# A change to a kernel

A Trainium2 kernel in Tile for eight cores. Each change is traced through the code before it is run; then its result is given, and at the end why.

## The inputs

From the reference program:

~~~python
kernel_name = 'mk_seq_postln_d1_jaxref_r4_f234b4'
~~~

The reference program's inputs, by name, type and shape, before any split over the cores:

~~~text
L0_attn_x: bfloat16 [16, 1024, 256]
L0_attn_W_in: bfloat16 [1024, 256]
L0_attn_b_in: bfloat16 [1024]
L0_attn_W_conv: bfloat16 [512, 1, 4]
L0_attn_b_conv: bfloat16 [512]
L0_attn_W_x: bfloat16 [544, 512]
L0_attn_b_x: bfloat16 [544]
L0_attn_W_out: bfloat16 [256, 512]
L0_attn_b_out: bfloat16 [256]
L0_attn_A_log: bfloat16 [512, 16]
L0_attn_D: bfloat16 [512]
L0_ffn_cn_w1: bfloat16 [256, 256]
L0_ffn_cn_b1: bfloat16 [256]
L0_ffn_cn_w2: bfloat16 [256, 128]
L0_ffn_cn_b2: bfloat16 [128]
L0_ffn_cn_w3: bfloat16 [128, 64]
L0_ffn_cn_b3: bfloat16 [64]
L0_ffn_cn_w4: bfloat16 [64, 1]
L0_ffn_cn_b4: bfloat16 [1]
L0_ffn_gc_w1: bfloat16 [256, 128]
L0_ffn_gc_b1: bfloat16 [128]
L0_ffn_gc_w2: bfloat16 [128, 64]
L0_ffn_gc_b2: bfloat16 [64]
L0_ffn_gc_w3: bfloat16 [64, 1]
L0_ffn_gc_b3: bfloat16 [1]
L0_ffn_adaptive_range: bfloat16 [1]
~~~

## The kernel

This version passes the check below. Parts that the changes do not touch are left out, as marked.

~~~python
from contextlib import contextmanager
import concourse.bass as bass
from concourse import mybir
from concourse.alu_op_type import AluOpType as ALU
from concourse.kernels.custom_comms.mesh import tile_mesh_allgather_device
from concourse.libnrt import PhysicalAddress, get_dma_mask_from_physical, logical_to_physical_core_id
from concourse.masks import make_identity
AF = mybir.ActivationFunctionType
F32, BF = mybir.dt.float32, mybir.dt.bfloat16
MANUAL = {mybir.EngineType.Activation, mybir.EngineType.PE, mybir.EngineType.DVE, mybir.EngineType.Pool}
GROUPS = [list(range(8))]
L, NH = 1024, 512
EPS = 1e-5
BASE = 0.1
LN_EXP = "natural_log_exp_and_others"
POOL_LAG = 3.9
PE_SPARE = 1.1
def input_shard_spec():
    return {"L0_attn_x": (("core_a", "core_b", "hbm"), None, None)}
def kernel(tc, ins, outs):
    nc = tc.nc
    with (
# ... lines 23 to 25 left out
        tc.tile_pool(name="dram", bufs=1, space=bass.MemoryType.DRAM) as dp,
# ... lines 27 to 33 left out
    def __init__(self, eng, dur, prio, after, fn, bank=False):
        self.eng, self.dur, self.prio, self.after, self.fn, self.bank = eng, dur, prio, after, fn, bank
        self.start = self.end = self.user = self.slot = None
class Plan:
    def __init__(self, banks):
        self.busy, self.held = {}, [[] for _ in range(banks)]
    def fit(self, eng, t, dur):
        for a, b in self.busy.get(eng, []):
            if t + dur <= a + 1e-9:
                break
            t = max(t, b)
        return t
# ... lines 46 to 77 left out
def in_order(ops, banks):
# ... lines 79 to 87 left out
    while queue:
# ... lines 89 to 96 left out
        if not queue[c]:
            del queue[c]
    return sorted(ops, key=lambda op: op.start)
class Kernel:
    def __init__(self, tc, ins, out, cp, sp, wp, dp, psB, psY, psM):
        self.tc, self.nc, self.ins, self.out = tc, tc.nc, ins, out
        self.cp, self.sp, self.wp, self.dp = cp, sp, wp, dp
        self.psB, self.psY, self.psM = psB, psY, psM
        self.wide = True
        self.flip = 0
    def bank(self):
        if self.wide:
            self.flip += 1
            if self.flip % 2:
                return self.psB.tile([128, L], F32, name="b", tag="b")[:, 0:NH]
        return self.psM.tile([128, NH], F32, name="m", tag="m")[:]
    def pm(self, p=128, w=NH):
        return self.bank()[:p, :w]
    def pt(self):
        if self.wide:
            self.flip += 1
            if self.flip % 2:
                return self.psB.tile([128, 2 * L], BF, name="bt", tag="b")[:, 0:L]
        return self.psM.tile([128, L], BF, name="mt", tag="m")[:]
    def ln_exp(self):
        self.nc.scalar.preload_act_table_set(LN_EXP)
    def I(self, k):
        return self.ins["L0_attn_" + k] if ("L0_attn_" + k) in self.ins else self.ins["L0_ffn_" + k]
    def load(self):
        nc, cp, sp, I = self.nc, self.cp, self.sp, self.I
        x, W = I("x"), I("W_in")
        self.xn = [[sp.tile([128, 4, 256], BF, name="xn", tag="yg", bufs=5) for _ in range(2)] for _ in range(2)]
        self.wnat = sp.tile([128, 8, 256], BF, name="wnat", tag="x1", bufs=1)
        ld = lambda q, o, i: q.dma_start(out=o, in_=i)
        blk = lambda a: a.rearrange("(b p) f -> p b f", p=128)
        S, A, G = nc.sync, nc.scalar, nc.gpsimd
        self.wconv = cp.tile([128, 4, 4], BF, name="wconv")
        self.browA = cp.tile([16, 128], BF, name="browA")
        self.browB = cp.tile([16, 128], BF, name="browB")
        self.wxn = sp.tile([128, 4, 512], BF, name="wxn", tag="st", bufs=1)
        self.wxn2 = self.wp.tile([32, 512], BF, name="wxn2", tag="u", bufs=2)
        self.alog = cp.tile([128, 4, 16], BF, name="alog")
        self.bB = cp.tile([1, 16], BF, name="bB")
        self.bC = cp.tile([16, 1], BF, name="bC")
# ... lines 141 to 153 left out
        self.bc_at = {"b_in": 0, "b_conv": 8, "b_x": 12}
        nc.vector.memset(self.browB[:], 0.0)
        r = 0
        for name, n in (("D", 4), ("b_out", 2), ("cn_b1", 2), ("cn_b2", 1), ("gc_b1", 1)):
# ... lines 158 to 167 left out
        self.won = sp.tile([128, 2, 512], BF, name="won", tag="yg", bufs=5)
        ld(S, self.won[:], blk(I("W_out")[:, :]))
        self.w1 = cp.tile([128, 2, 256], BF, name="w1")
        ld(S, self.w1[:], blk(I("cn_w1")[:, :]))
        self.b1r = cp.tile([128, 128], BF, name="b1r")
        G.memset(self.b1r[:], 0.0)
        ld(S, self.b1r[0:2, :], row(I("cn_b1")[:]))
        self.w2 = cp.tile([128, 2, 128], BF, name="w2")
        ld(S, self.w2[:], blk(I("cn_w2")[:, :]))
        self.w3 = cp.tile([128, 128], BF, name="w3")
        G.memset(self.w3[:, 64:128], 0.0)
        ld(S, self.w3[:, 0:64], I("cn_w3")[:, :])
        self.w4 = cp.tile([64, 2], BF, name="w4")
        ld(S, self.w4[:, 0:1], I("cn_w4")[:, :])
        ld(S, self.w4[:, 1:2], I("gc_w3")[:, :])
        self.g1 = cp.tile([128, 2, 128], BF, name="g1")
        ld(S, self.g1[:], blk(I("gc_w1")[:, :]))
        self.g2 = cp.tile([128, 64], BF, name="g2")
        ld(S, self.g2[:], I("gc_w2")[:, :])
        self.scal = cp.tile([128, 3], BF, name="scal")
        for i, k in enumerate(("cn_b4", "gc_b3", "adaptive_range")):
            ld(S, self.scal[:, i:i + 1], I(k)[None, :].to_broadcast([128, 1]))
    def setup_early(self):
        nc, cp = self.nc, self.cp
        self.ident = cp.tile([128, 128], BF, name="ident")
        make_identity(nc, self.ident[:])
        self.xT = []
        for s in range(2):
            self.xT.append(cp.tile([128, 2, L], BF, name=f"xT{s}"))
        self.wi = cp.tile([128, 2, 512], BF, name="wi")
        self.wr = cp.tile([128, 2, 512], BF, name="wr")
        self.wx = cp.tile([128, 4, 544], BF, name="wx")
        self.wo = cp.tile([128, 4, 256], BF, name="wo")
        self.bcol = cp.tile([128, 32], F32, name="bcol")
        self.one1 = cp.tile([1, 128], BF, name="one1")
        nc.vector.memset(self.one1[:], 1.0)
        self.eps = cp.tile([128, 1], F32, name="eps")
        nc.vector.memset(self.eps[:], EPS)
        self.carry = cp.tile([128, 64], F32, name="carry")
    def copy(self, eng, out, in_):
        if eng is self.nc.scalar:
            eng.activation(out, in_, AF.Copy)
        else:
            eng.tensor_copy(out, in_)
    def make_bcol(self, src, at):
        p = self.pt()
        self.nc.tensor.transpose(p[:, 0:16], src[:], self.ident[:16, :16])
        self.nc.vector.tensor_copy(self.bcol[:, at:at + 16], p[:, 0:16])
    def bc(self, name, i=0, p=128):
        c = self.bc_at[name] + i
        return self.bcol[:p, c:c + 1]
    def make_xT(self, s, h, eng):
        nc = self.nc
        def issue():
            p = self.pt()
            for k in range(2):
                for b in range(4):
                    c = k * NH + b * 128
                    nc.tensor.transpose(p[:, c:c + 128], self.xn[s][h][:, b, k * 128:(k + 1) * 128], self.ident[:])
            return p
        self.mm(issue, lambda p: self.copy(eng, self.xT[s][:, :, h * NH:(h + 1) * NH], p.rearrange("p (k t) -> p k t", k=2)), pe=0.53)
    def setup_w(self, dst, b0, eng):
        nc = self.nc
        p = self.pt()
        for k in range(2):
            for d in range(4):
                c = k * 512 + d * 128
                nc.tensor.transpose(p[:, c:c + 128], self.wnat[:, b0 + d, k * 128:(k + 1) * 128], self.ident[:])
        self.copy(eng, dst[:].rearrange("p a b -> p (a b)"), p)
    def setup_conv(self, d):
        nc = self.nc
        if d == 0:
            self.dgw = self.cp.tile([128, 4, 4, 128], BF, name="dgw")
        for tap in range(4):
            (nc.vector if d < 3 else nc.gpsimd).tensor_scalar(out=self.dgw[:, d, tap, :], in0=self.ident[:], scalar1=self.wconv[:, d, tap:tap + 1], scalar2=None, op0=ALU.mult)
    def setup_wx2(self, eng):
        nc = self.nc
        p = self.pt()
        for k in range(4):
            nc.tensor.transpose(p[:, k * 32:(k + 1) * 32], self.wxn2[:, k * 128:(k + 1) * 128], self.ident[:32, :32])
        self.copy(eng, self.wx[:, :, 512:544], p[:, 0:128].rearrange("p (a b) -> p a b", a=4))
    def setup_wx_first(self, eng):
        nc = self.nc
        p = self.pt()
        for k in range(4):
            nc.tensor.transpose(p[:, k * 128:(k + 1) * 128], self.wxn[:, 0, k * 128:(k + 1) * 128], self.ident[:])
        self.copy(eng, self.wx[:, :, 0:128], p[:, 0:512].rearrange("p (a b) -> p a b", a=4))
    def setup_wx_rest(self, eng):
        nc = self.nc
        for k2 in range(2):
            p = self.pt()
            for j in range(2):
                for o in range(1, 4):
                    c = j * 384 + (o - 1) * 128
                    nc.tensor.transpose(p[:, c:c + 128], self.wxn[:, o, (2 * k2 + j) * 128:(2 * k2 + j + 1) * 128], self.ident[:])
            self.copy(eng, self.wx[:, 2 * k2:2 * k2 + 2, 128:512], p[:, 0:768].rearrange("p (a b) -> p a b", a=2))
    def setup_A(self):
        nc, cp = self.nc, self.cp
        ea = cp.tile([128, 64], F32, name="ea")
        nc.scalar.activation(ea[:], self.alog[:].rearrange("p a b -> p (a b)"), AF.Exp)
        self.negA = cp.tile([128, 64], F32, name="negA")
        nc.gpsimd.tensor_scalar(out=self.negA[:], in0=ea[:], scalar1=-1.0, scalar2=None, op0=ALU.mult)
    def setup_D(self):
        nc = self.nc
        self.dD = self.cp.tile([128, 4, 128], BF, name="dD")
        for d in range(4):
            nc.vector.tensor_scalar(out=self.dD[:, d, :], in0=self.ident[:], scalar1=self.bc("D", d), scalar2=None, op0=ALU.mult)
    def setup_consts(self):
        nc, cp = self.nc, self.cp
        V = nc.gpsimd
        self.cm = cp.tile([128, 2, 256], BF, name="cm")
        V.memset(self.cm[:], -1.0 / 256)
        for k in range(2):
            V.tensor_scalar(out=self.cm[:, k, k * 128:(k + 1) * 128], in0=self.ident[:], scalar1=-1.0 / 256, scalar2=None, op0=ALU.add)
        self.ones = cp.tile([128, 128], BF, name="ones")
        V.memset(self.ones[:], 1.0 / 256)
        self.sg = cp.tile([128, 4], F32, name="sg")
        V.memset(self.sg[0:64, 0:1], 1.0)
        V.memset(self.sg[64:128, 0:1], -1.0)
    def setup_late(self):
        nc, cp = self.nc, self.cp
        V = nc.gpsimd
        self.t_pool += 1.6
        bo = cp.tile([128, 2], BF, name="bo")
        b0 = self.bc_at["b_out"]
        V.tensor_copy(bo[:], self.bcol[:, b0:b0 + 2])
        self.w4r = cp.tile([128, 128], BF, name="w4r")
        V.memset(self.w4r[:], 0.0)
        self.g3r = cp.tile([64, 128], BF, name="g3r")
        V.tensor_copy(self.w4r[0:64, :], self.w4[:, 0:1].to_broadcast([64, 128]))
        V.tensor_copy(self.g3r[:], self.w4[:, 1:2].to_broadcast([64, 128]))
        self.hb = cp.tile([128, 2], F32, name="hb")
        V.tensor_scalar(out=self.hb[:], in0=self.scal[:, 0:2], scalar1=0.5, scalar2=None, op0=ALU.mult)
        ar = cp.tile([128, 1], F32, name="ar")
        V.tensor_copy(ar[:], self.scal[:, 2:3])
        for i, c in ((1, 0.3), (2, 0.7)):
            V.tensor_scalar(out=self.sg[:, i:i + 1], in0=self.sg[:, 0:1], scalar1=ar[:], scalar2=c, op0=ALU.mult, op1=ALU.mult)
        V.tensor_scalar(out=self.sg[:, 3:4], in0=self.sg[:, 0:1], scalar1=BASE, scalar2=None, op0=ALU.mult)
        yield "next"
        yield "next"
        self.boc = cp.tile([128, 2], F32, name="boc")
        def wout(d2):
            p = self.pm()
            for j in range(2):
                d = 2 * d2 + j
                for k in range(2):
                    nc.tensor.matmul(p[:, j * 256:(j + 1) * 256], self.won[:, k, d * 128:(d + 1) * 128], self.cm[:, k, :], start=(k == 0), stop=(k == 1))
            return p
        def bout():
            p = self.pm(128, 2)
            for m in range(2):
                for k in range(2):
                    nc.tensor.matmul(p[:, m:m + 1], self.cm[:, k, m * 128:(m + 1) * 128], bo[:, k:k + 1], start=(k == 0), stop=(k == 1))
            return p
        for d2 in range(2):
            self.mm(lambda: wout(d2), lambda p, d2=d2: self.copy(nc.scalar, self.wo[:, 2 * d2:2 * d2 + 2, :].rearrange("p a b -> p (a b)"), p))
            yield 0.6
        self.mm(bout, lambda p: self.copy(nc.scalar, self.boc[:], p), pe=0.1)
        yield 0.2
    def start_seq(self, s):
# ... lines 328 to 332 left out
        for j in range(2):
            t = sp.tile([128, 2, L + 4], BF, name="xp", tag="o", bufs=2)
# ... lines 335 to 337 left out
        self.bt[s] = sp.tile([128, 8, 16], BF, name="bt", tag="bt", bufs=2)
        self.cd[s] = self.dp.tile([16, L], BF, name=f"cd{s}")
        self.dg[s] = [None] * 16
    def need(self, lst, d, tag, dt=BF):
        if lst[d] is None:
            lst[d] = self.sp.tile([128, L], dt, name=tag, tag=tag, bufs=5)
        return lst[d]
    def mm(self, issue, evac, pe=1.05):
        self.pe += pe
        if self.direct:
            evac(issue())
            return
        if len(self.pending) == 2:
            self.pending.pop(0)()
        p = issue()
        self.pending.append(lambda: evac(p))
    def drain(self):
        while self.pending:
            self.pending.pop(0)()
    def pro_xp(self, s, d, h, eng):
        nc, t = self.nc, h * NH
        def issue():
            p = self.pm()
            for k in range(2):
                nc.tensor.matmul(p, self.wi[:, k, d * 128:(d + 1) * 128], self.xT[s][:, k, t:t + NH], start=(k == 0), stop=(k == 1))
            return p
        def evac(p):
            o = self.xp[s][d][:, 3 + t:3 + t + NH]
            if eng is nc.scalar:
                eng.activation(o, p, AF.Identity, bias=self.bc("b_in", d))
            else:
                eng.tensor_scalar(out=o, in0=p, scalar1=self.bc("b_in", d), scalar2=None, op0=ALU.add)
        self.mm(issue, evac, pe=0.52)
    def pro_xi(self, s, d, h, fn):
        nc, t = self.nc, h * NH
        xi = self.need(self.xi[s], d, "xi")
        def issue():
            p = self.pm()
            for tap in range(4):
                nc.tensor.matmul(p, self.dgw[:, d, tap, :], self.xp[s][d][:, t + tap:t + tap + NH], start=(tap == 0), stop=(tap == 3))
            return p
        self.mm(issue, lambda p: nc.scalar.activation(xi[:, t:t + NH], p, fn, bias=self.bc("b_conv", d)))
    def pro_res(self, s, d, h, fn=AF.Identity):
        nc, t = self.nc, h * NH
        o = self.need(self.sres[s], d, "sres")
        def issue():
            p = self.pm()
            for k in range(2):
                nc.tensor.matmul(p, self.wr[:, k, d * 128:(d + 1) * 128], self.xT[s][:, k, t:t + NH], start=(k == 0), stop=(k == 1))
            return p
        self.mm(issue, lambda p: nc.scalar.activation(o[:, t:t + NH], p, fn, bias=self.bc("b_in", 4 + d)), pe=0.52)
    def pro_delta(self, s, d, h, fn=AF.Identity):
        nc, t = self.nc, h * NH
        o = self.need(self.dl[s], d, "dl", F32)
        def issue():
            p = self.pm()
            for k in range(4):
                nc.tensor.matmul(p, self.wx[:, k, d * 128:(d + 1) * 128], self.xi[s][k][:, t:t + NH], start=(k == 0), stop=(k == 3))
            return p
        self.mm(issue, lambda p: nc.scalar.activation(o[:, t:t + NH], p, fn, bias=self.bc("b_x", d)))
    def inplace(self, t, fn):
        self.nc.scalar.activation(t[:], t[:], fn)
    def pro_c(self, s, h, eng):
        nc, t = self.nc, h * NH
        def issue():
            p = self.pm(16)
            for k in range(4):
                nc.tensor.matmul(p, self.wx[:, k, 528:544], self.xi[s][k][:, t:t + NH], start=(k == 0), stop=(k == 3))
            return p
        def evac(p):
            c_sb = self.wp.tile([16, NH], BF, name="c_sb", tag="c_sb", bufs=1)
            if eng is nc.scalar:
                eng.activation(c_sb[:], p, AF.Identity, bias=self.bC[:])
            else:
                eng.tensor_scalar(out=c_sb[:], in0=p, scalar1=self.bC[:], scalar2=None, op0=ALU.add)
            nc.sync.dma_start(out=self.cd[s][:, t:t + NH], in_=c_sb[:])
        self.mm(issue, evac)
    def pro_b(self, s, h, eng):
        nc = self.nc
        def issue():
            p = self.pm(128, 64)
            for j in range(4):
                b, o = 4 * h + j, p[:, j * 16:(j + 1) * 16]
                for k in range(4):
                    nc.tensor.matmul(o, self.xi[s][k][:, b * 128:(b + 1) * 128], self.wx[:, k, 512:528], start=(k == 0), stop=False)
                nc.tensor.matmul(o, self.one1[:, 0:128], self.bB[:], start=False, stop=True)
            return p
        self.mm(issue, lambda p: self.copy(eng, self.bt[s][:, 4 * h:4 * h + 4, :].rearrange("p a b -> p (a b)"), p), pe=0.8)
    def pro_diag(self, s, n, h0=0, nh=2):
        nc = self.nc
        if self.dg[s][n] is None:
            self.dg[s][n] = self.sp.tile([128, 8, 128], BF, name="dg", tag="dg", bufs=18)
        t = self.dg[s][n]
        lo, k = 4 * h0, 4 * nh
        self.t_pool += 0.13 * k
        nc.gpsimd.affine_select(out=t[:, lo:lo + k, :], in_=self.bt[s][:, lo:lo + k, n:n + 1].to_broadcast([128, k, 128]), pattern=[[0, k], [-1, 128]],
                                compare_op=ALU.is_equal, fill=0.0, base=0, channel_multiplier=1)
    def pro_u(self, s, d, h0=0, nh=2, eng=None, evac=None, lag=0):
        nc = self.nc
        sl = slice(h0 * NH, (h0 + nh) * NH)
        if self.ut[s][d] is None:
            self.ut[s][d] = self.sp.tile([128, 8, 128], BF, name="ut", tag="ut", bufs=2)
        ut = self.ut[s][d]
        u = self.wp.tile([128, L], BF, name="u", tag="u", bufs=2)
        (eng or nc.gpsimd).tensor_tensor(out=u[:, sl], in0=self.dl[s][d][:, sl], in1=self.xi[s][d][:, sl], op=ALU.mult)
        if eng is None:
            self.t_pool += 1.04 * nh
        else:
            self.t_dve += 0.6 * nh
        for _ in range(lag):
            yield
        def issue():
            p = self.pt()
            for b in range(4 * h0, 4 * (h0 + nh)):
                nc.tensor.transpose(p[:, b * 128:(b + 1) * 128], u[:, b * 128:(b + 1) * 128], self.ident[:])
            return p
        self.mm(issue, lambda p: self.copy(evac or nc.scalar, ut[:, 4 * h0:4 * (h0 + nh), :].rearrange("p a b -> p (a b)"), p[:, sl]), pe=0.53)
    def side_u(self, *key):
        while key not in self.dl_ok:
            yield
        if key not in self.ut_ok:
            if key in ((0, 0, 1), (0, 1, 0)):
                yield from self.pro_u(*key, 1, eng=self.nc.vector, lag=1)
            else:
                yield from self.pro_u(*key[:2], *(key[2:] and (key[2], 1)), lag=5 if len(key) == 2 else 3)
            yield
        self.ut_ok.add(key)
    def now(self, gen):
        for _ in gen:
            pass
    def dl_ready(self, j):
        s, d, n, h = self.units[j]
        return (s, d, h or 0) in self.dl_ok or (s, d) in self.dl_ok
    def ut_key(self, j):
        s, d, n, h = self.units[j]
        return (s, d, h) if (s, d) in ((0, 0), (0, 1)) else (s, d)
    def u_exp(self, j):
        nc = self.nc
        s, d, n, h = self.units[j]
        a = self.wp.tile([128, L], F32, name="a", tag="a", bufs=6)
        q = d * 16 + n
        if h is None:
            nc.scalar.activation(a[:], self.dl[s][d][:], AF.Exp, scale=self.negA[:, q:q + 1])
        else:
            for k in range(2):
                nc.scalar.activation(a[:, k * NH:(k + 1) * NH], self.dl[s][d][:, h * NH:(h + 1) * NH], AF.Exp, scale=self.negA[:, q + k:q + k + 1])
        self.ua[j] = a
    def u_c(self, j):
        nc = self.nc
        s, d, n, h = self.units[j]
        c = self.wp.tile([128, L], BF, name="c", tag="c", bufs=4)
        if h is None:
            nc.sync.dma_start(out=c[:], in_=self.cd[s][n:n + 1, :].to_broadcast([128, L]))
        else:
            t = h * NH
            nc.sync.dma_start(out=c[:].rearrange("p (j t) -> p j t", j=2), in_=self.cd[s][n:n + 2, t:t + NH][None, :, :].to_broadcast([128, 2, NH]))
        self.uc[j] = c
    def u_b(self, j):
        nc = self.nc
        s, d, n, h = self.units[j]
        b = self.psB.tile([128, L], F32, name="b", tag="b")
        for i in range(8):
            t, m = (i, n) if h is None else (4 * h + i % 4, n + i // 4)
            nc.tensor.matmul(b[:, i * 128:(i + 1) * 128], self.ut[s][d][:, t, :], self.dg[s][m][:, t, :], start=True, stop=True)
        self.ub[j] = b
    def hc_engine(self, lag):
        self.t_dve += 2.22
        t = max(self.t_pool, self.t_dve) + 2.07
        if t - self.t_dve > lag:
            self.t_dve += 0.75
            return self.nc.vector
        self.t_pool = t
        return self.nc.gpsimd
    def u_scan(self, j, hc_eng):
# ... lines 512 to 514 left out
        hh = self.wp.tile([128, L], BF, name="h", tag="h", bufs=4)
        hc = self.wp.tile([128, L], BF, name="hc", tag="hc", bufs=4)
        q = d * 16 + n
        if h is None:
            nc.vector.tensor_tensor_scan(out=hh[:], data0=a[:], data1=b[:], initial=0.0, op0=ALU.mult, op1=ALU.add)
        else:
            for k in range(2):
                sl = slice(k * NH, (k + 1) * NH)
                nc.vector.tensor_tensor_scan(out=hh[:, sl], data0=a[:, sl], data1=b[:, sl], initial=self.carry[:, q + k:q + k + 1] if h else 0.0, op0=ALU.mult, op1=ALU.add)
            if h == 0:
                nc.gpsimd.tensor_copy(self.carry[:, q:q + 2], hh[:].rearrange("p (j t) -> p j t", j=2)[:, :, NH - 1])
        hc_eng.tensor_tensor(out=hc[:], in0=hh[:], in1=c[:], op=ALU.mult)
        self.uhc[j] = hc
    def u_y(self, j):
# ... lines 529 to 532 left out
        if n == 0:
            self.y = self.psY.tile([128, L], F32, name="y", tag="y")
# ... lines 535 to 538 left out
        for k in range(2):
            o = self.y[:, 0:NH] if pair else self.y[:, k * NH:(k + 1) * NH]
            if k == 0 and self.pe < 0.3 and j < len(self.units) - 4:
                nc.tensor.matmul(o, self.warm[:, 0:128], self.warm[:], start=False, stop=False)
            nc.tensor.matmul(o, self.ident[:], hc[:, k * NH:(k + 1) * NH], start=False, stop=last and (k == 1 or not pair))
        if last:
            self.t_dve += 0.6 if pair else 1.15
            if self.yg[s][d] is None:
                self.yg[s][d] = self.sp.tile([128, L], BF, name="yg", tag="yg", bufs=5)
            sl = slice(h * NH, (h + 1) * NH) if pair else slice(0, L)
            nc.vector.tensor_tensor(out=self.yg[s][d][:, sl], in0=self.y[:, 0:NH] if pair else self.y[:], in1=self.sres[s][d][:, sl], op=ALU.mult)
            self.yg_ok = j
    def start_epi(self, s):
        self.x1[s] = self.sp.tile([128, 2, L], BF, name="x1", tag="x1", bufs=1)
        self.msum = self.wp.tile([128, 4], F32, name="msum", tag="msum", bufs=1)
    def ln1(self, s, h):
        nc, wp = self.nc, self.wp
        sl = slice(h * NH, (h + 1) * NH)
        if self.wide:
            sq = wp.tile([128, 2, NH], BF, name="sq", tag="h", bufs=4)
            cen = wp.tile([128, 2, NH], F32, name="cen", tag="a", bufs=6)
            rs = wp.tile([128, L], F32, name="rs", tag="a", bufs=6)[:, :NH]
        else:
            sq = wp.tile([128, 2, NH], BF, name="sq", tag="h2", bufs=1)
            cen = wp.tile([128, 2, NH], F32, name="cen", tag="h1", bufs=1)
            rs = wp.tile([128, NH], F32, name="rs", tag="h3", bufs=1)[:]
        def lin(m):
            p = self.pm()
            for k in range(2):
                nc.tensor.matmul(p, self.cm[:, k, m * 128:(m + 1) * 128], self.xT[s][:, k, sl], start=(k == 0), stop=False)
            for d in range(4):
                nc.tensor.matmul(p, self.wo[:, d, m * 128:(m + 1) * 128], self.yg[s][d][:, sl], start=False, stop=(d == 3))
            return p
        def evac(m, p):
            if self.wide:
                nc.vector.tensor_scalar(out=cen[:, m, :], in0=p, scalar1=self.boc[:, m:m + 1], scalar2=None, op0=ALU.add)
            else:
                nc.scalar.activation(cen[:, m, :], p, AF.Identity, bias=self.boc[:, m:m + 1])
            nc.scalar.activation(sq[:, m, :], p, AF.Square, bias=self.boc[:, m:m + 1])
        def var():
            p = self.pm()
            for m in range(2):
                nc.tensor.matmul(p, self.ones[:], sq[:, m, :], start=(m == 0), stop=(m == 1))
            return p
        def root(p):
            nc.scalar.activation(rs, p, AF.Ln, bias=self.eps[:])
            nc.scalar.activation(rs, rs, AF.Exp, scale=-0.5)
# ... lines 586 to 588 left out
        yield "next"
        self.drain()
        yield "next"
        self.mm(var, root, pe=0.52)
        yield 1.1
        yield "next"
        self.drain()
        yield "next"
        for m in range(2):
            nc.vector.scalar_tensor_tensor(out=self.x1[s][:, m, sl], in0=cen[:, m, :], scalar=1.0, in1=rs, op0=ALU.mult, op1=ALU.mult,
                                           accum_out=self.msum[:, 2 * m + h:2 * m + h + 1])
    def gmean(self, s):
        nc, wp = self.nc, self.wp
        self.mean = wp.tile([128, 2], BF, name="mean", tag="mean", bufs=1)
        mf = wp.tile([128, 2], F32, name="mf", tag="mf", bufs=1)
        nc.vector.tensor_tensor(out=mf[:], in0=self.msum[:, 0:4:2], in1=self.msum[:, 1:4:2], op=ALU.add)
        nc.vector.tensor_scalar(out=self.mean[:], in0=mf[:], scalar1=1.0 / L, scalar2=None, op0=ALU.mult)
    def gnet(self, s):
        nc, wp = self.nc, self.wp
# ... lines 608 to 611 left out
        a1 = wp.tile([128, 1], BF, name="ga1", tag="ga1", bufs=1)
# ... lines 613 to 616 left out
        a2 = wp.tile([64, 1], BF, name="ga2", tag="ga2", bufs=1)
# ... lines 618 to 621 left out
        tg = wp.tile([128, 1], F32, name="tg", tag="tg", bufs=1)
        nc.scalar.activation(tg[:], p, AF.Tanh, scale=0.5, bias=self.hb[:, 1:2])
        self.c0 = wp.tile([128, 1], F32, name="c0", tag="c0", bufs=1)
        self.tg = tg
        yield
    def gset(self):
        self.nc.vector.tensor_scalar(out=self.c0[:], in0=self.tg[:], scalar1=self.sg[:, 2:3], scalar2=self.sg[:, 3:4], op0=ALU.mult, op1=ALU.add)
    def rsqrt(self, v):
        nc, wp = self.nc, self.wp
        I32 = mybir.dt.int32
        y = wp.tile([128, 4], F32, name="rsy", tag="rsy", bufs=1)
        t = wp.tile([128, 4], F32, name="rst", tag="rst", bufs=1)
        nc.vector.tensor_scalar(out=t[:].bitcast(I32), in0=v.bitcast(I32), scalar1=1, scalar2=None, op0=ALU.logical_shift_right)
        nc.vector.tensor_scalar(out=y[:].bitcast(I32), in0=t[:].bitcast(I32), scalar1=-1.0, scalar2=float(0x5F3759DF), op0=ALU.mult, op1=ALU.add)
        for _ in range(2):
            nc.vector.scalar_tensor_tensor(out=t[:], in0=y[:], scalar=-0.5, in1=y[:], op0=ALU.mult, op1=ALU.mult)
            nc.vector.tensor_tensor(out=t[:], in0=t[:], in1=v, op=ALU.mult)
            nc.vector.scalar_tensor_tensor(out=y[:], in0=t[:], scalar=1.5, in1=y[:], op0=ALU.add, op1=ALU.mult)
        return y
    def keep_warm(self, n=1, w=NH):
        for _ in range(n):
            self.nc.tensor.matmul(self.cold[:, 0:w], self.warm[:, 0:128], self.warm[:, 0:w], start=True, stop=True)
    def net_tiles(self):
        self.h1 = self.wp.tile([128, 2, L], BF, name="h1", tag="h1", bufs=1)
        self.h2 = self.wp.tile([128, L], BF, name="h2", tag="h2", bufs=1)
        self.h3 = self.wp.tile([128, L], BF, name="h3", tag="h3", bufs=1)
    def o_tile(self):
        return self.sp.tile([128, 2, L + 4], BF, name="o", tag="o", bufs=2)
    def stage1(self, sl, o):
        nc = self.nc
        for m in range(2):
            p = self.pm()[:, :sl.stop - sl.start]
            for k in range(2):
                nc.tensor.matmul(p, self.w1[:, k, m * 128:(m + 1) * 128], o[:, k, sl], start=(k == 0), stop=(k == 1))
            nc.scalar.activation(self.h1[:, m, sl], p, AF.Gelu, bias=self.bc("cn_b1", m))
    def stage2(self, sl):
        nc = self.nc
        p = self.pm()[:, :sl.stop - sl.start]
        for k in range(2):
            nc.tensor.matmul(p, self.w2[:, k, :], self.h1[:, k, sl], start=(k == 0), stop=(k == 1))
        nc.scalar.activation(self.h2[:, sl], p, AF.Gelu, bias=self.bc("cn_b2"))
    def stage3(self, sl):
        nc = self.nc
        p = self.pm()[:, :sl.stop - sl.start]
        nc.tensor.matmul(p, self.w3[:], self.h2[:, sl], start=True, stop=True)
        nc.scalar.activation(self.h3[:, sl], p, AF.Gelu, bias=self.bc("cn_b3"))
    def stage4(self, sl):
        nc, wp = self.nc, self.wp
        p = self.pm()[:, :sl.stop - sl.start]
        nc.tensor.matmul(p, self.w4r[:], self.h3[:, sl], start=True, stop=True)
        th = wp.tile([128, NH], BF, name="th", tag="th", bufs=2)[:, :sl.stop - sl.start]
        nc.scalar.activation(th, p, AF.Tanh, scale=0.5, bias=self.hb[:, 0:1])
        return th
    def update(self, sl, th, o, no):
        for _ in self.update_parts(sl, th, o, no):
            pass
    def update_parts(self, sl, th, o, no):
        nc, wp = self.nc, self.wp
        w = sl.stop - sl.start
        self.t_dve += 1.9
        cps = wp.tile([128, NH], BF, name="cps", tag="cps", bufs=2)[:, :w]
        nc.vector.tensor_scalar(out=cps, in0=th, scalar1=self.sg[:, 1:2], scalar2=self.c0[:], op0=ALU.mult, op1=ALU.add)
        mm = wp.tile([128, 2, NH], BF, name="mm", tag="mm", bufs=2)[:, :, :w]
        nc.vector.tensor_tensor(out=mm, in0=cps[:, None, :].to_broadcast([128, 2, w]), in1=o[:, :, sl], op=ALU.mult)
        yield
        nc.vector.tensor_tensor(out=no[:, 0, sl], in0=o[:, 0, sl], in1=mm[:, 1, :], op=ALU.add)
        nc.vector.tensor_tensor(out=no[:, 1, sl], in0=o[:, 1, sl], in1=mm[:, 0, :], op=ALU.subtract)
    def ln2_mm(self, b2, src, p, first):
        for j in range(2):
            for k in range(2):
                t = src[:, k, b2 * 256:(b2 + 1) * 256].rearrange("p (c j) -> p j c", j=2)[:, j, :]
                self.nc.tensor.matmul(p[:, j * 256:(j + 1) * 256], t, self.cm[:, k, :], start=first and j + k == 0, stop=not first and j + k == 2)
        return p
    def ln2_sq(self, p, ss):
        junk = self.wp.tile([128, 256], BF, name="junk", tag="junk", bufs=1)
        for j in range(2):
            self.nc.scalar.activation(junk[:], p[:, j * 256:(j + 1) * 256], AF.Square, accum_out=ss[:, j:j + 1])
    def ln2(self, s, b2, o):
        nc, wp = self.nc, self.wp
        def evac(p):
            ss = wp.tile([128, 2], F32, name="ss", tag="ss", bufs=2)
            self.ln2_sq(p, ss)
            rs = wp.tile([128, 2], F32, name="rs2", tag="rs2", bufs=2)
            nc.scalar.activation(rs[:], ss[:], AF.Ln, scale=1.0 / 256, bias=self.eps[:])
            nc.scalar.activation(rs[:], rs[:], AF.Exp, scale=-0.5)
            for j in range(2):
                nc.scalar.activation(self.st[:, 2 * b2 + j, :], p[:, j * 256:(j + 1) * 256], AF.Copy, scale=rs[:, j:j + 1])
        def issue():
            p = self.ln2_mm(b2, self.x1[s], self.pm(), True)
            return self.ln2_mm(b2, o, p, False)
        self.mm(issue, evac)
    def ln2_pair_end(self, c0, ps, ss, by_act):
        nc, wp = self.nc, self.wp
        if by_act:
            rs = wp.tile([128, 4], F32, name="rs4", tag="rs4", bufs=1)
            nc.scalar.activation(rs[:], ss[:], AF.Ln, scale=1.0 / 256, bias=self.eps[:])
            nc.scalar.activation(rs[:], rs[:], AF.Exp, scale=-0.5)
        else:
            v = wp.tile([128, 4], F32, name="rsv", tag="rsv", bufs=1)
            nc.vector.tensor_scalar(out=v[:], in0=ss[:], scalar1=1.0 / 256, scalar2=EPS, op0=ALU.mult, op1=ALU.add)
            rs = self.rsqrt(v[:])
        for c, p in enumerate(ps):
            for j in range(2):
                q = self.st[:, 2 * (c0 + c) + j, :]
                r = rs[:, 2 * c + j:2 * c + j + 1]
                if by_act and j:
                    nc.scalar.activation(q, p[:, j * 256:(j + 1) * 256], AF.Copy, scale=r)
                else:
                    nc.vector.tensor_scalar(out=q, in0=p[:, j * 256:(j + 1) * 256], scalar1=r, scalar2=None, op0=ALU.mult)
    def gather(self, s, b, every):
        nc = self.nc
        tile_mesh_allgather_device(self.tc, every[:], self.st[:, b, :], "R p f -> S p R f", replica_groups=GROUPS)
        yield "next"
        yield "next"
        o = self.out[:, :, :].rearrange("(r s) (b p j) f -> s b j p r f", s=2, p=128, j=2)[s]
        nc.sync.dma_start(out=o[b // 2, b % 2], in_=every[:])
    @contextmanager
    def first_core(self, s):
        nc, tc = self.nc, self.tc
        ET = mybir.EngineType
        recv = []
        for b2 in range(4):
            recv.append([self.sp.tile([128, 4, 512], BF, name="rv", tag="dl", bufs=5) if b2 < 2 else self.wp.tile([128, 4, 512], BF, name="rv", tag="a", bufs=6) for _ in range(2)])
# ... lines 745 to 763 left out
    def gate(self, u):
        while self.ui < u:
            yield None
    def rest0(self):
        nc = self.nc
        self.make_xT(0, 1, nc.scalar)
        yield "next"
        self.drain()
        self.setup_wx_rest(nc.scalar)
        self.pro_xp(0, 0, 1, nc.scalar)
        yield "next"
        half = lambda t, h: t[:, h * NH:(h + 1) * NH]
        spl = lambda d, h: nc.scalar.activation(half(self.dl[0][d], h), half(self.dl[0][d], h), AF.Softplus)
        self.drain()
        self.pro_xp(0, 1, 1, nc.scalar)
        self.pro_xp(0, 2, 1, nc.scalar)
        yield "next"
        self.drain()
        self.pro_delta(0, 1, 0)
        self.pro_xp(0, 3, 1, nc.scalar)
        yield "next"
        self.drain()
        spl(1, 0)
        self.ln_exp()
        self.dl_ok.add((0, 1, 0))
        self.side.append(self.side_u(0, 1, 0))
        self.setup_w(self.wr, 4, nc.scalar)
        yield "next"
        for d in range(4):
            self.pro_xi(0, d, 1, AF.Identity)
            yield "next"
        self.drain()
        self.hold = self.direct = True
        for d in range(2):
# ... lines 798 to 808 left out
        self.pro_b(0, 1, nc.scalar)
        self.drain()
        spl(0, 1)
        self.dl_ok.add((0, 0, 1))
        self.side.append(self.side_u(0, 0, 1))
        self.ln_exp()
        for n in range(4):
# ... lines 816 to 819 left out
        yield "next"
        self.drain()
        self.c_ok.add((0, 1))
        yield "next"
# ... lines 824 to 830 left out
        yield "next"
        self.drain()
        spl(1, 1)
        self.dl_ok.add((0, 1, 1))
        self.side.append(self.side_u(0, 1, 1))
        for d in range(2, 4):
            self.inplace(self.dl[0][d], AF.Softplus)
# ... lines 838 to 847 left out
    def res_burst(self, s, ds):
        self.drain()
        self.hold = self.direct = True
        for k, d in enumerate(ds):
            for h in range(2):
                self.pro_res(s, d, h, AF.Silu)
            if k < len(ds) - 1:
                yield "next"
        self.ln_exp()
        self.hold = self.direct = False
        yield 4.0
    def pro1(self):
        nc, s = self.nc, 1
        yield from self.gate(18)
        self.start_seq(1)
        for d in range(5):
# ... lines 864 to 866 left out
                    yield 0.57
            if d == 4:
                yield from self.gate(35)
            if d:
                for h in range(2):
                    self.pro_xi(s, d - 1, h, AF.Identity)
                    yield 0.57
        yield "next"
        self.drain()
        for t in self.xi[s] + self.sres[0][2:]:
            self.inplace(t, AF.Silu)
        self.ln_exp()
        yield 8.3
        for h in range(2):
            self.pro_b(s, h, nc.scalar)
            yield 0.6
            self.pro_c(s, h, nc.scalar)
            yield 0.9
        yield "next"
        self.drain()
        self.b_done = True
        self.c_ok.add((1, 0))
        self.c_ok.add((1, 1))
        yield from self.gate(36)
        for d in range(4):
            if d == 3:
                yield from self.gate(47)
            for h in range(2):
                self.pro_delta(s, d, h)
                yield 0.57
        yield "next"
        self.drain()
        for d in range(4):
            self.inplace(self.dl[s][d], AF.Softplus)
            self.dl_ok.add((s, d))
        self.ln_exp()
        yield 6.4
        self.side.append(self.side_u(s, 0))
        yield from self.res_burst(s, (0, 1, 2, 3))
        yield from self.setup_late()
    def epi0(self):
        s = 0
        yield from self.gate(67)
        self.start_epi(s)
        for h in range(2):
            yield from self.ln1(s, h)
        self.gmean(s)
        H = [slice(0, NH), slice(NH, L)]
        o = self.x1[s]
        for i in range(3):
            yield 2.0
            self.drain()
            self.hold = True
            self.net_tiles()
            for h in H:
                self.stage1(h, o)
                yield "next"
            g = self.gnet(s) if i == 0 else iter(())
            for st in (self.stage2, self.stage3):
                next(g, None)
                for h in H:
                    st(h)
                yield "next"
            next(g, None)
            th = [self.stage4(h) for h in H]
            self.ln_exp()
            self.hold = False
            yield "next"
            no = self.o_tile()
            if i == 0:
                self.gset()
            for h, t in zip(H, th):
                self.update(h, t, o, no)
                yield "next"
            o = no
        self.st = self.sp.tile([128, 8, 256], BF, name="st", tag="st", bufs=1)
        for b2 in range(4):
            self.ln2(s, b2, o)
            yield 1.9
        yield "next"
        self.drain()
        yield from self.gate(97)
        every = [self.sp.tile([128, 8, 256], BF, name="every", tag="dl", bufs=5) for _ in range(2)]
        self.side.append(self.gathers(s, every))
    def gathers(self, s, every):
        for b in range(8):
            yield from self.gather(s, b, every[b % 2])
    def epi1a(self):
        s = 1
        yield from self.gate(115)
        self.start_epi(s)
        yield from self.ln1(s, 0)
        yield 3.0
        yield "next"
        self.drain()
        self.hold = True
        self.net_tiles()
# ... lines 964 to 971 left out
    def tail_lin(self, m):
        nc, s, sl = self.nc, 1, slice(NH, L)
        p = self.pm()
        for k in range(2):
            nc.tensor.matmul(p, self.cm[:, k, m * 128:(m + 1) * 128], self.xT[s][:, k, sl], start=(k == 0), stop=False)
        for d in range(3):
            nc.tensor.matmul(p, self.wo[:, d, m * 128:(m + 1) * 128], self.yg[s][d][:, sl], start=False, stop=False)
        self.ps.append(p)
    def tail(self):
        nc, wp, s, ps = self.nc, self.wp, 1, self.ps
        A, P, V = nc.scalar, nc.tensor, nc.vector
        self.direct = True
        N = len(self.units)
# ... lines 985 to 987 left out
        self.cold = self.psY.tile([128, L], F32, name="cold", tag="y")
        sq = wp.tile([128, 2, NH], BF, name="sq", tag="h", bufs=4)
        rs = wp.tile([128, L], F32, name="rs", tag="a", bufs=6)[:, :NH]
        bank = [self.psB.tile([128, L], F32, name="b", tag="b")[:, 0:NH] for _ in range(2)] + ps
# ... lines 992 to 998 left out
        th = wp.tile([128, L], BF, name="tht", tag="hc", bufs=4)
# ... lines 1000 to 1009 left out
        W = 256
        C = [slice(c * W, (c + 1) * W) for c in range(L // W)]
        ot = [self.o_tile(), self.o_tile()]
        self.st = self.sp.tile([128, 8, 256], BF, name="st", tag="st", bufs=1)
        src = [x1, ot[0], ot[1], ot[0]]
        ss = wp.tile([128, L], F32, name="sst", tag="a", bufs=6)
        which = wp.tile([128, L], BF, name="which", tag="c", bufs=4)
# ... lines 1017 to 1023 left out
        def add(eng, dur, prio, after, fn, bank=False, of=None):
            op = Op(eng, dur, prio, [a for a in after if a], fn, bank)
            if of:
                of.user = op
            ops.append(op)
            return op
        mh = wp.tile([128, 4], BF, name="mh", tag="mh", bufs=1)
        mean = add("V", 0.1, -1, [], lambda op: V.tensor_scalar(out=mh[:], in0=self.msum[:], scalar1=1.0 / L, scalar2=None, op0=ALU.mult))
        a1 = wp.tile([128, 1], BF, name="ga1", tag="ga1", bufs=1)
        a2 = wp.tile([64, 1], BF, name="ga2", tag="ga2", bufs=1)
        tg = wp.tile([128, 1], F32, name="tg", tag="tg", bufs=1)
        self.c0 = wp.tile([128, 1], F32, name="c0", tag="c0", bufs=1)
        self.tg = tg
        def g1(op):
            for k in range(4):
                P.matmul(bank[op.slot][:, 0:1], self.g1[:, k // 2, :], mh[:, k:k + 1], start=(k == 0), stop=(k == 3))
# ... lines 1040 to 1047 left out
        def chunk(c):
            sl, last, last0 = C[c], None, None
            for i in range(3):
                if i or c > 1:
                    pb = add("P", 0.26, c, [last0 or q1], lambda op: P.matmul(bank[op.slot], self.b1r[:], which[:, :NH], start=True, stop=False), True)
                    def s1(op, i=i, pb=pb):
                        p = bank[pb.slot]
                        for k in range(2):
                            for m in range(2):
                                P.matmul(p[:, m * W:(m + 1) * W], self.w1[:, k, m * 128:(m + 1) * 128], src[i][:, k, sl], start=False, stop=(k == 1 and m == 1))
                    last = add("P", 0.52, c, [last, pb], s1)
                    last = add("A", 0.48, c, [last], lambda op, pb=pb: A.activation(self.h1[:, :, sl], bank[pb.slot].rearrange("p (m t) -> p m t", m=2), AF.Gelu), of=pb)
                    def s2(op):
                        for k in range(2):
                            P.matmul(bank[op.slot][:, 0:W], self.w2[:, k, :], self.h1[:, k, sl], start=(k == 0), stop=(k == 1))
# ... lines 1063 to 1072 left out
                last = add("V", 0.4, c, [last], lambda op, up=up: next(up, None))
            ends.append(last0)
            pl = add("P", 0.55, c, [last0], lambda op: self.ln2_mm(c, x1, bank[op.slot], True), True)
            last = add("P", 0.55, c, [last, pl], lambda op: self.ln2_mm(c, src[3], bank[pl.slot], False))
            def square(op, j):
                q = bank[pl.slot][:, j * 256:(j + 1) * 256]
                junk = wp.tile([128, 256], BF, name="junk", tag="junk", bufs=1)
                A.activation(junk[:], q, AF.Square, accum_out=ss[c][:, j:j + 1])
            s0 = add("A", 0.36, c, [last], lambda op: square(op, 0))
            s1 = add("A", 0.36, c, [last], lambda op: square(op, 1))
            def root(op):
                if op.eng == "A":
                    A.activation(ss[c], ss[c], AF.Ln, scale=1.0 / 256, bias=self.eps[:])
                    A.activation(ss[c], ss[c], AF.Exp, scale=-0.5)
                else:
                    nc.gpsimd.tensor_scalar(out=ss[c], in0=ss[c], scalar1=1.0 / 256, scalar2=EPS, op0=ALU.mult, op1=ALU.add)
                    nc.gpsimd.tensor_tensor(out=ss[c], in0=ss[c], in1=half, op=ALU.pow)
# ... lines 1090 to 1094 left out
            def row(op, j):
                q = bank[pl.slot][:, j * 256:(j + 1) * 256]
                if op.eng == "A":
                    A.activation(self.st[:, 2 * c + j, :], q, AF.Copy, scale=ss[c][:, j:j + 1])
                else:
                    V.tensor_scalar(out=self.st[:, 2 * c + j, :], in0=q, scalar1=ss[c][:, j:j + 1], scalar2=None, op0=ALU.mult)
# ... lines 1101 to 1112 left out
    def diags(self, n):
        while self.b_done and self.dn <= min(n, 15):
            self.pro_diag(1, self.dn)
            self.dn += 1
    def step(self):
        c = next(self.bg[0], False)
        if c is False:
            self.bg.pop(0)
            return True
        if c is None or c == "next":
            return False
        self.credit -= c
        return True
    def pump(self, budget):
        self.pe = 0.0 if self.hold else max(self.pe - PE_SPARE, 0.0)
        if not self.hold:
            self.drain()
        for g in list(self.side):
            if next(g, False) is False:
                self.side.remove(g)
        self.credit = min(self.credit + budget, 2.0)
        while self.bg and (self.hold or (self.credit > 0 and self.pe < PE_SPARE)) and self.step():
            pass
    def flush(self, done):
        k = 0
        while not done():
            self.step()
            k += 1
            assert k < 500, "gated"
    def exps(self, i):
        k = 1 if i < 40 and self.ne > i + 2 and i % 2 == 0 else 2
        while k and self.ne < len(self.units) and self.ne <= i + 5 and not self.hold and self.dl_ready(self.ne):
            self.u_exp(self.ne)
            self.ne += 1
            k -= 1
    def run(self):
# ... lines 1149 to 1154 left out
        self.pe = 0.0
        self.pending, self.side = [], []
        self.ut_ok = {(0, 0, 0)}
        self.t_dve = self.t_pool = 0.0
# ... lines 1159 to 1162 left out
        V, A = nc.vector, nc.scalar
# ... lines 1164 to 1166 left out
        warm = self.warm = self.cp.tile([128, NH], BF, name="warm")
# ... lines 1168 to 1202 left out
        self.direct = True
        self.now(self.pro_u(0, 0, 0, 1, eng=V, evac=V))
        c[0]()
        self.wide = self.direct = False
# ... lines 1207 to 1211 left out
        N = len(units)
# ... lines 1213 to 1217 left out
        for i, (s, d, n, h) in enumerate(units):
# ... lines 1219 to 1222 left out
            if not self.hold:
                self.drain()
            if self.half1 and self.dh < 16:
                for _ in range(2):
                    self.pro_diag(0, self.dh, 1, 1)
                    self.dh += 1
            self.exps(i)
            if self.ne <= i:
                self.flush(lambda: not self.hold and self.dl_ready(i))
                self.exps(i)
            while self.ncl < N and self.ncl <= i + 3:
                s1, _, _, h1 = units[self.ncl]
                if not ((s1, h1 or 0) in self.c_ok and (s1, 1 if h1 is None else h1) in self.c_ok):
                    break
                self.u_c(self.ncl)
                self.ncl += 1
            if i + 1 < N:
                s1, d1, n1, h1 = units[i + 1]
                if s1 == 1 and d1 == 0:
                    self.flush(lambda: self.b_done)
                    self.diags(n1)
                if i + 1 == 16:
                    self.flush(lambda: self.half1 and (0, 1) in self.c_ok)
                key = self.ut_key(i + 1)
                if key not in self.ut_ok:
                    self.flush(lambda: key in self.dl_ok)
                    while self.side:
                        self.now(self.side.pop(0))
                    if key not in self.ut_ok:
                        self.now(self.pro_u(*key[:2], *(key[2:] and (key[2], 1))))
                    self.drain()
                    self.ut_ok.add(key)
                self.u_b(i + 1)
            if i == N - 1:
                self.flush(lambda: not self.bg)
                self.drain()
                self.ps = []
                for m in range(2):
                    self.u_y(N - 4 + m)
                    self.tail_lin(m)
            self.u_scan(i, nc.vector if i == N - 1 else self.hc_engine(9.0 if i < 2 else POOL_LAG if i < N - 6 else 2.4))
            if 3 <= i < N - 1:
                self.u_y(i - 3)
# ... lines 1266 to 1279 left out
~~~

## The check

Each version is built for the chip and then run in the instruction-level simulator with its race detector on. The run must end, and the outputs must be finite and agree with the reference within bounds. A version can fail by a data race, a semaphore race, a deadlock, NaN or inf, wrong values, a read of memory that it has not written, or a refusal by the build. The simulator fills memory that was never written with NaN and refuses most reads of bytes that still belong to an earlier tile. Tile gives a tile its slot at its first write; tiles of one tag take their slots in the order in which the code first writes them, while other ready work may be reordered; a deadlock over slots is found when the kernel is built. The race detector takes semaphore waits and drains, with what follows from them, as order. Queue order serves between TensorE's matmuls and transposes, except in the row-tile case below; on another engine it does not order a compute instruction's write after an earlier compute instruction's read, whatever the distance. It also counts as data races, when nothing orders them, two engines on one PSUM bank and 32-partition quadrant, reads included; two matmuls from different row tiles of one tiling mode into one bank and quadrant; and two Pool instructions in which different Q7 cores both read or both write the same 16 partitions, the cores being counted from each operand's start partition. A wait on an engine's compute instruction covers its earlier compute instructions. Most reads of SBUF or PSUM bytes last written under another tensor's name are refused, padding included.

## Change 1, to the kernel above

~~~diff
--- before.py
+++ after.py
@@ -456,11 +456,12 @@
         while key not in self.dl_ok:
             yield
         if key not in self.ut_ok:
-            if key in ((0, 0, 1), (0, 1, 0)):
-                yield from self.pro_u(*key, 1, eng=self.nc.vector, lag=1)
+            if key[0] == 0 and key[1] < 2:
+                yield from self.pro_u(*key, 1, eng=self.nc.vector, lag=1 - key[2])
             else:
                 yield from self.pro_u(*key[:2], *(key[2:] and (key[2], 1)), lag=5 if len(key) == 2 else 3)
             yield
+            self.drain()
         self.ut_ok.add(key)
     def now(self, gen):
         for _ in gen:
@@ -900,8 +901,9 @@
             self.inplace(self.dl[s][d], AF.Softplus)
             self.dl_ok.add((s, d))
         self.ln_exp()
+        yield "next"
+        self.side.append(self.side_u(s, 0))
         yield 6.4
-        self.side.append(self.side_u(s, 0))
         yield from self.res_burst(s, (0, 1, 2, 3))
         yield from self.setup_late()
     def epi0(self):
~~~

### Trace

1. The hunks in order.
 a. `side_u` condition: `key in ((0, 0, 1), (0, 1, 0))` becomes `key[0] == 0 and key[1] < 2`, and `lag=1` becomes `lag=1 - key[2]`. It touches the engine of the u product, tags `u` and `ut`, and one psM tile.
 b. `side_u` gains `self.drain()` after its `yield`. It touches `pending` and the psM evacuations.
 c. `pro1`: `yield "next"` is added, and the append of `side_u(s, 0)` moves ahead of `yield 6.4`. It touches `u`, `ut[1][0]`, `dl[1][0]` and `xi[1][0]`.

2. Hunk a, keys. `ut_key` returns three elements for (0,0) and (0,1), and the printed appends are (0,1,0), (0,0,1) and (0,1,1), so `key[2]` exists. The lags are 1, 0 and 0. Key (0,0,0) starts in `ut_ok`. Keys (0,2), (0,3) and (1,d) take the else branch as before. Only (0,1,1) changes engine, from Pool with lag 3 to DVE with lag 0; (0,0,1) loses one lag.

3. Operands of (0,1,1): `u[:, 512:1024]` BF, `dl[0][1]` F32, `xi[0][1]` BF, all SBUF with 128 partitions. That is the form (0,0,1) already takes on DVE, starting in quadrant 0 for both inputs, so the Trainium skill's different-quadrant hang for VectorE does not arise. Writers: `spl(1, 1)` stands before `dl_ok.add((0, 1, 1))`. The Silu of xi half 1 falls in lines left out, but (0,0,1) and the delta matmuls need the same xi.

4. Does lag 0 let the transposes read `u` unwritten? The `tensor_tensor` is emitted first and the transposes follow in `issue`. Tile orders the pair by dependency; the lag is only emission distance. The transposes read blocks 4 to 7, columns 512 to 1023, exactly what was written; `copy` reads `p[:, sl]`, the same columns.

5. Slots of tag `u`, bufs=2. The sequence is wxn2, u(0,0,0), u(0,1,0), u(0,0,1), u(0,1,1), and so on. A slot can be held across pumps only by a lagged generator. Lag 0 emits product and transposes in one `next`, so (0,1,1) now holds its slot for a shorter stretch of the program than with lag 3. Even if (0,2) and (0,3) follow it closely, the pressure is lower than before.

6. Slots of `ut`, bufs=2. (0,0,1) and (0,1,1) write second halves of tiles that already exist, `ut[0][0]` and `ut[0][1]`. No slot is taken, and blocks 4 to 7 have no earlier reader, since h=0 units use blocks 0 to 3.

7. Hunk b. Can `drain` run an evacuation before its matmuls, or twice? `pending` receives `evac(p)` only after `issue()`, and `drain` pops each once. Under `hold` the pump itself does not drain, so formerly a key could enter `ut_ok` with its copy still pending; now the copy is emitted first, and `u_b` reads after it. Earlier evacuation also frees psM sooner. In direct mode `res_burst` drains before setting `direct`, so `pending` is empty.

8. Hunk c, first trip. The in-place Softplus on `dl[1][d]` and `dl_ok.add` come before the append, so `side_u(1,0)` never spins in `now`. After "next", the following pump runs the background, appends, and charges 6.4. The pump after that emits the Pool product; lag 5 then delays the transposes. `xi[1]` got its Silu much earlier in `pro1`.

9. Does `ut[1][0]` take a slot too early? It is the fifth tile, so it reuses the slot of `ut[0][2]`. Units: eight per (d,h) for d 0 and 1, giving 0 to 31; (0,2) is 32 to 47; (0,3) is 48 to 63. `pro1` passes `gate(47)` before delta d=3, and `u_b(47)` was emitted at i=46. Every reader of `ut[0][2]` therefore precedes the write. `ut[0][3]` is needed at `u_b(48)`, in iteration 47, so its copy precedes too, unless the pump stands ahead of that line; lag 5 covers that gap. The readers of older `u` tiles are out for the same reason.

10. Middle trip: `res_burst` may start while the lag runs. Then the transposes go direct, with one psM tile issued and copied at once. The Copy on ScalarE sits among Silu calls; the Trainium skill states that copy is filler in every table set. If they went before, `res_burst` drains first.

11. Timing: `t_dve` and `t_pool` shift `hc_engine` choices and `pe` shifts background pacing. Either engine is legal for `hc`, and the gates and flushes still force readiness. The placement of the (0,2) side append is left out and rests on no changed line.

12. Weighing: no fault followed from a printed line. The riskiest new access is the earlier write of `ut[1][0]`, closed by `yield from self.gate(47)` ahead of delta d=3. The forecast is a pass, with the unseen pacing in `rest0` and `run` as the residue.

Verdict before the run: it passes the check (chance of passing: 86 in 100).

### Result

The version passed the check.

## Why change 1 passed

A near version read memory that it had not written, or went out of bounds:

~~~text
concourse.bass_interp.WorkerFailure: Worker process crashed during simulation: 1 (exit code 1), 2 (exit code 1), 3 (exit code 1), 4 (exit code 1), 5 (exit code 1), 6 (exit code 1), 7 (exit code 1), 8 (exit code 1)
Worker 1 raised RuntimeError: Attempt to read data for sbuf tensor ut_3228 (id: 562) accessed memory that's potentially conflicting with
- ut_2480 (line 439, id: 419)
(The other workers' errors are in this exception's `raised`, and on stderr.)
~~~

From that version to this one:

~~~diff
--- before.py
+++ after.py
@@ -462,4 +462,5 @@
                 yield from self.pro_u(*key[:2], *(key[2:] and (key[2], 1)), lag=5 if len(key) == 2 else 3)
             yield
+            self.drain()
         self.ut_ok.add(key)
     def now(self, gen):
~~~

The risk is that `u_b` gets the key before the copy that fills `ut` is emitted. Outside direct mode `mm` only appends the evacuation to `pending`. `pump` and the start of each main-loop iteration drain it only `if not self.hold`. While `epi0` has set `self.hold = True` with direct off, `side_u` could issue its transposes, yield once and run `self.ut_ok.add(key)` with the copy still pending. The main loop then skips its whole `if key not in self.ut_ok` block, whose own `self.drain()` would have helped, and `u_b` reads a tile with no write.

`self.drain()` before `ut_ok.add` emits that copy first. The near version differs by that line alone, and its message fits: a read of `ut_3228` meets bytes of `ut_2480`, an earlier `ut` tile in a slot of the two-slot tag. The half-1 keys of (0,0) and (0,1) write into the first two `ut` tiles, which have no earlier `ut` tile in their slots, so the tile is likely that of a later key, (1,1) or after, under `epi0`'s hold; the message names no key or reader.

The old kernel lacked the line too; likely its pacing kept those copies outside a hold. The rule comes from the code and the check: a tile must itself be written in program order before it is read, since most reads of bytes that still belong to an earlier tile are refused.

On a chip. No chip run of this version is shown, and a pass in the simulator leaves that open.

The trace in hindsight. The forecast was right. Step 7 decided it: it saw that under `hold` a key could enter `ut_ok` "with its copy still pending" and that the added drain emits the copy first.

Step 12 is false where it says "The riskiest new access is the earlier write of `ut[1][0]`": the near version failed without the drain although it kept `gate(47)`, so the line to name was `self.drain()`.

Step 9's slot and unit counts recount correctly, but its close, "for the same reason", skips a link: `u` is read by the transposes in `pro_u`, and key (0, 2) enters `ut_ok` only after its own are issued, so by its unit counts `u_b(32)`, well before the gate, already follows those of key (0, 2). Step 3 is wrong that (0,0,1) needs the same xi as (0,1,1): its product reads `xi[0][0]`, and of the two only the delta matmuls, which read all four tiles, need `xi[0][1]`. Step 11 and the (0,1,1) timing in step 5 rested on left-out pacing; the pass settles those doubts in the simulator.

To carry over. When background work publishes a "ready" key after a deferred evacuation, check that the evacuation is emitted before the key in every mode, above all while a hold flag suspends the usual draining; a change in pacing can expose the gap.
